# A change to a kernel

A Trainium2 kernel in raw Bass. Each change is traced through the code before it is run; then its result is given, and at the end why.

## The inputs

From the reference program:

~~~python
kernel_name = 'mk_flamingo_gated_d2_seqx_r8_8f09aa'
~~~

The reference program's inputs, by name, type and shape:

~~~text
x: float32 [1, 1024, 128]
ctx_768: float32 [1, 6404, 96]
mask_BxS_bf1: bool [1, 1024]
mask_BxS2_bf1: bool [1, 6404]
g_xattn: float32 [2]
g_ffn: float32 [2]
L0_xattn_Wq: float32 [128, 128]
L0_xattn_Wk: float32 [96, 128]
L0_xattn_Wv: float32 [96, 128]
L0_xattn_W_film_in: float32 [128, 256]
L0_xattn_b_film_in: float32 [256]
L0_xattn_W_film_out: float32 [128, 256]
L0_xattn_b_film_out: float32 [256]
L0_xattn_g_norm_in: float32 [128]
L0_xattn_b_norm_in: float32 [128]
L0_xattn_g_norm_out: float32 [128]
L0_xattn_b_norm_out: float32 [128]
L0_xattn_g_ffn: float32 [128]
L0_xattn_b_ffn: float32 [128]
L0_xattn_W1: float32 [128, 512]
L0_xattn_b1: float32 [512]
L0_xattn_W2: float32 [512, 128]
L0_xattn_b2: float32 [128]
L0_xattn_log_dt: float32 [128]
L0_xattn_A_re: float32 [128, 64]
L0_xattn_A_im: float32 [128, 64]
L0_xattn_C_re: float32 [128, 64]
L0_xattn_C_im: float32 [128, 64]
L0_xattn_D_skip: float32 [128]
L0_xattn_mod_gate: float32 []
L0_ffn_U1: float32 [128, 32]
L0_ffn_V1: float32 [32, 512]
L0_ffn_b1: float32 [512]
L0_ffn_U2: float32 [512, 32]
L0_ffn_V2: float32 [32, 128]
L0_ffn_b2: float32 [128]
L1_xattn_wq: float32 [128, 128]
L1_xattn_bq: float32 [128]
L1_xattn_wk: float32 [96, 128]
L1_xattn_bk: float32 [128]
L1_xattn_wv: float32 [96, 128]
L1_xattn_bv: float32 [128]
L1_xattn_wo: float32 [128, 128]
L1_xattn_bo: float32 [128]
L1_ffn_gate_w: float32 [128, 8]
L1_ffn_gate_b: float32 [8]
L1_ffn_w1: float32 [8, 128, 512]
L1_ffn_b1: float32 [8, 512]
L1_ffn_w2: float32 [8, 512, 128]
L1_ffn_b2: float32 [8, 128]
L1_ffn_ln_g: float32 [128]
L1_ffn_ln_b: float32 [128]
~~~

## The kernel

This version passes the check below. Parts that the changes do not touch are left out, as marked.

~~~python
import numpy as np
import concourse.bass as bass
from concourse import mybir
from contextlib import ExitStack
F32 = mybir.dt.float32
BF16 = mybir.dt.bfloat16
U8 = mybir.dt.uint8
U32 = mybir.dt.uint32
I32 = mybir.dt.int32
ALU = mybir.AluOpType
ACT = mybir.ActivationFunctionType
AX = mybir.AxisListType
P = 128
T = 1024
NT = T // P
TB = 512
NB = T // TB
D = 128
# ... lines 19 to 21 left out
GP = NG * P
GROUP = 512
NGROUP = -(-GP // GROUP)
# ... lines 25 to 27 left out
NS = 64
KTAP = 32
HID = 512
RANK = 32
E = 8
# ... lines 33 to 39 left out
ROUND = 12582912.0
# ... lines 41 to 63 left out
def program(nc, A, whole):
    stage_sems = {}
    stage = [0]
    def S(name):
        if name not in stage_sems:
            stage_sems[name] = nc.alloc_semaphore(name=f"{name}_{stage[0]}")
        return stage_sems[name]
# ... lines 71 to 78 left out
    def sb(ctx, name, shape, dt=F32):
        return ctx.enter_context(nc.sbuf_tensor(name, shape, dt))
    SPARE[:] = [whole.enter_context(nc.semaphore("spare"))]
    V, C, M, PL = nc.vector, nc.scalar, nc.tensor, nc.gpsimd
    dchain = Chain(V, S("dve_chain"))
# ... lines 84 to 86 left out
    ps = whole.enter_context(nc.psum_tensor("ps", [P, 8, 512], F32))
    k1_parts = nc.dram_tensor("k1_parts", [LEVELS, P, GP], BF16).ap()
    v1_rows = nc.dram_tensor("v1_rows", [H1 // 4, P, NG * 4 * VW], F32).ap()
    v0_rows = nc.dram_tensor("v0_rows", [P, NG, D], F32).ap()
    xn_rows = nc.dram_tensor("xn_rows", [P, NT, D], F32).ap()
# ... lines 92 to 101 left out
    quarter = sb(whole, "quarter", [P, 1])
    gt = sb(whole, "gt", [P, 4])
    stats = sb(whole, "stats", [P, NT, 6])
    mv = sb(whole, "mv", [P, NT, 2])
    vare = sb(whole, "vare", [P, NT])
    sdev = sb(whole, "sdev", [P, NT])
    rstd = sb(whole, "rstd", [P, NT])
    c_t = sb(whole, "c_t", [P, NT, D])
    q1_parts = nc.dram_tensor("q1_parts", [LEVELS, P, T], BF16).ap()
    def every_tile(row):
        return row[:, :].unsqueeze(1).to_broadcast([P, NT, D])
    def flat(tile):
        return tile[:, :, :].rearrange("p a b -> p (a b)")
    def ln_stats(src, ready, wait=True):
# ... lines 116 to 126 left out
    def ln_sqrt(count, ready, done):
        C.wait_ge(ready, count)
        C.activation(sdev[:, :], vare[:, :], ACT.Sqrt).then_inc(done, 1)
    def ln_apply(dst, src, done, count, out_sem):
        V.wait_ge(done, count)
        dchain(V.reciprocal(rstd[:, :], sdev[:, :]))
        for t in range(NT):
            V.tensor_scalar(dst[:, t, :], src[:, t, :], mv[:, t, 0:1], rstd[:, t:t + 1],
                            ALU.subtract, ALU.mult).then_inc(out_sem, 1)
# ... lines 136 to 139 left out
    taps = sb(whole, "taps", [P, NT, D])
# ... lines 141 to 144 left out
    with ExitStack() as b1:
        xnT = flat(c_t)
        xn_first = sb(b1, "xn_first", [P, NT, D])
# ... lines 148 to 171 left out
        sh, sn, cs = (small(n) for n in ("sh", "sn", "cs"))
        er, ei, nr, ni, den, t1, t2 = (small(n) for n in ("er", "ei", "nr", "ni", "den", "t1", "t2"))
# ... lines 174 to 179 stand in the diff
        table = lambda name: sb(b1, name, [P, KTAP, D])
        phase, mag, work = table("phase"), table("mag"), table("work")
# ... lines 182 to 190 stand in the diff
            return (7, 0) if i % 2 == 0 else (1, 2)
        STORE_LAG = 3
# ... lines 193 to 196 left out
        with nc.Block() as block:
            @block.sync
            def _(sp):
# ... lines 200 to 206 left out
                for dst, name in ((a_re, "A_re"), (a_im, "A_im"), (c_re, "C_re"), (c_im, "C_im")):
                    sp.dma_start(dst[:, :], A["L0_xattn_" + name]).then_inc(S("s4_in"), 16)
                sp.dma_start(ldt[:, :], A["L0_xattn_log_dt"].rearrange("(p a) -> p a", a=1)).then_inc(S("s4_in"), 16)
                sp.dma_start(steps[:, :], A["steps"].partition_broadcast(P)).then_inc(S("s4_in"), 16)
                sp.dma_start(dskip[:, :], A["L0_xattn_D_skip"].unsqueeze(0)).then_inc(S("s4_in"), 16)
                sp.dma_start(mask_t8[:, :], A["mask_BxS_bf1"].rearrange("o (n p) -> p (o n)", p=P),
                             allow_slow_non_contiguous=True).then_inc(S("mask_t_in"), 16)
                def store(j):
                    wj = width(j)
                    sp.wait_ge(S("k1_h"), j + 1)
                    sp.wait_ge(S("k1_split"), j + 1)
                    sp.dma_start(k1_parts[:, :, j * GROUP:j * GROUP + wj].rearrange("l p g -> p l g"),
                                 kl1[:, j % 2, :, 0:wj]).then_inc(S(f"k1_out{j % 2}"), 16)
                    sp.wait_ge(S("v1_evac"), j + 1)
                    at, n = 4 * j * 4 * VW, wj // P * 4 * VW
                    sp.dma_start(v1_rows[:, :, at:at + n].rearrange("q p x -> p q x"),
                                 v1g[:, j % 2, :, :, :, :].rearrange("p q c h v -> p q (c h v)")[:, :, 0:n])\
                        .then_inc(S(f"v1_out{j % 2}"), 16)
                    sp.wait_ge(S("v0_evac"), j + 1)
# ... lines 226 to 236 stand in the diff
                        sp.wait_ge(S("ctx_pad"), 1)
                        full = (G - i * GROUP) // P
# ... lines 239 to 242 left out
                                     A["ctx_768"][0, G - lastv:G, :]).then_inc(S(f"ctx_in{i % NR}"), 16)
                    else:
# ... lines 245 to 250 stand in the diff
                for r in range(VSLOTS):
                    sp.wait_ge(S(f"v0_out{r}"), 16 * len(range(r, NGROUP, VSLOTS)))
                sp.wait_ge(S("xn_out"), 16)
                for r in range(2):
                    sp.wait_ge(S(f"k1_out{r}"), 16 * stores(NGROUP, r))
                    sp.wait_ge(S(f"v1_out{r}"), 16 * stores(NGROUP, r))
            @block.gpsimd
            def _(pool):
                PL.memset(quarter[:, :], QUARTER).then_inc(S("quarter_ready"), 1)
                PL.memset(mask8[:, :], 0).then_inc(S("mask8_zero"), 1)
                pool.wait_ge(S("mask8_zero"), 1)
                PL.memset(v1g[:, :, :, :, :, DH1:VW].rearrange("p r q c h v -> p (r q c h) v"), 1.0).then_inc(S("v1_ones"), 1)
                pool.wait_ge(S("v1_ones"), 1)
                PL.dma_start(bv1[:, :], A["L1_xattn_bv"].partition_broadcast(P)).then_inc(S("bv_in"), 16)
                PL.dma_start(bk1[:, :], A["L1_xattn_bk"].rearrange("(p a) -> p a", a=1)).then_inc(S("bk_in"), 16)
# ... lines 266 to 280 left out
                for i in range(NGROUP):
                    w, r = width(i), i % 2
                    pool.wait_ge(S("k1_h"), i + 1)
                    pchain(PL.tensor_tensor(res1[:, 0:w], k1f[:, r, 0:w], kl1[:, r, 0, 0:w], ALU.subtract))
                    pchain(PL.tensor_copy(kl1[:, r, 1, 0:w], res1[:, 0:w]))
                    PL.tensor_tensor(kl1[:, r, 2, 0:w], res1[:, 0:w], kl1[:, r, 1, 0:w], ALU.subtract)\
                        .then_inc(S("k1_split"), 1)
                    pool.wait_ge(S("k1_split"), i + 1)
# ... lines 289 to 322 stand in the diff
                act.wait_ge(S("xnT_ps"), 1)
# ... lines 324 to 327 left out
                C.activation(sn[:, :], tau[:, :], ACT.Sin, scale=TURN).then_inc(S("trig_ready"), 1)
                C.activation(sh[:, :], tau[:, :], ACT.Sin, scale=TURN / 2).then_inc(S("trig_ready"), 1)
                act.wait_ge(S("bk_in"), 16)
                for i in range(NGROUP):
# ... lines 332 to 342 left out
                    C.activation(k1f[:, r, 0:w], ps[:, 6, 0:w], ACT.Identity, bias=bk1[:, 0:1]).then_inc(S("k1_evac"), 1)
                    act.wait_ge(S("k1_evac"), i + 1)
# ... lines 345 to 347 left out
                    C.copy(K0[:, i * GROUP:i * GROUP + w], ps[:, 5, 0:w]).then_inc(S("k0_evac"), 1)
# ... lines 349 to 351 left out
                    C.copy(V0[:, i % VSLOTS, 0:w // P, :],
                           ps[:, v_banks(i)[0], 0:w].rearrange("p (c k) -> p c k", k=P)).then_inc(S("v0_evac"), 1)
                    if i == ACT_AT["b_mag"]:
# ... lines 355 to 370 stand in the diff
                    if i == ACT_AT["a_mag2"]:
                        s4_mag(rateA[:, :], HALF_STEPS)
            @block.vector
            def _(dve):
                tt = lambda o, a, b, op: dchain(V.tensor_tensor(o, a, b, op))
                ts = lambda o, a, s1, s2, o1, o2=ALU.bypass: dchain(V.tensor_scalar(o, a, s1, s2, o1, o2))
                a = lambda t: t[:, :]
                over_d = lambda t: t.unsqueeze(1).to_broadcast([P, KTAP, D])
                over_steps = steps[:, :].unsqueeze(2).to_broadcast([P, KTAP, D])
                table_ = lambda t: t[:, :, :]
# ... lines 381 to 388 stand in the diff
                    ts(a(rr), a(a_re), dt[:, 0:1], None, ALU.mult)
                    ts(a(t1), a(a_im), dt[:, 0:1], float(0.5 / np.pi), ALU.mult, ALU.mult)
                    ts(a(t2), a(t1), ROUND, ROUND, ALU.add, ALU.subtract)
                    V.tensor_tensor(a(tau), a(t1), a(t2), ALU.subtract).then_inc(S("tau_ready"), 1)
                    dve.wait_ge(S("tau_ready"), 1)
                    for half in (slice(0, NS), slice(NS, 2 * NS)):
                        V.tensor_copy(rows[:, 0, half], a(rr)).then_inc(S("rate_rows"), 1)
                        V.tensor_copy(rows[:, 1, half], a(tau)).then_inc(S("rate_rows"), 1)
                def s4_roots():
                    ts(a(z), a(rr), -18.0, 1.0 / 16, ALU.max, ALU.mult)
                    ts(a(q), a(z), 1.0 / 9, 1.0, ALU.mult, ALU.add)
                    for k in range(8, 1, -1):
                        dchain(V.scalar_tensor_tensor(a(q), a(z), 1.0 / k, a(q), ALU.mult, ALU.mult))
                        ts(a(q), a(q), 1.0, None, ALU.add)
                    tt(a(e1), a(z), a(q), ALU.mult)
                    for _ in range(4):
                        dchain(V.scalar_tensor_tensor(a(e1), a(e1), 2.0, a(e1), ALU.add, ALU.mult))
                def s4_coefficients():
                    dve.wait_ge(S("trig_ready"), 2)
                    tt(a(t1), a(sh), a(sh), ALU.mult)
                    ts(a(cs), a(t1), -2.0, 1.0, ALU.mult, ALU.add)
                    tt(a(er), a(e1), a(cs), ALU.mult)
                    dchain(V.scalar_tensor_tensor(a(er), a(t1), -2.0, a(er), ALU.mult, ALU.add))
                    dchain(V.scalar_tensor_tensor(a(ei), a(e1), 1.0, a(sn), ALU.add, ALU.mult))
                    tt(a(nr), a(c_re), a(er), ALU.mult)
                    tt(a(t1), a(c_im), a(ei), ALU.mult)
                    tt(a(nr), a(nr), a(t1), ALU.subtract)
                    tt(a(ni), a(c_re), a(ei), ALU.mult)
                    tt(a(t1), a(c_im), a(er), ALU.mult)
                    tt(a(ni), a(ni), a(t1), ALU.add)
                    tt(a(den), a(a_re), a(a_re), ALU.mult)
                    tt(a(t1), a(a_im), a(a_im), ALU.mult)
                    tt(a(den), a(den), a(t1), ALU.add)
                    dchain(V.reciprocal(a(den), a(den)))
                    tt(a(t1), a(nr), a(a_re), ALU.mult)
                    tt(a(t2), a(ni), a(a_im), ALU.mult)
                    tt(a(t1), a(t1), a(t2), ALU.add)
                    tt(a(t1), a(t1), a(den), ALU.mult)
                    tt(a(t2), a(ni), a(a_re), ALU.mult)
                    tt(a(z), a(nr), a(a_im), ALU.mult)
                    tt(a(t2), a(t2), a(z), ALU.subtract)
# ... lines 430 to 436 stand in the diff
                    dchain(V.tensor_copy(rowsT[:, 0:2, :], ps[:, 3, 0:2 * D].rearrange("p (a d) -> p a d", d=D)))
                    ts(a(rateA), rowsT[:, 0, :], float(KTAP), None, ALU.mult)
                    ts(a(turnsA), rowsT[:, 1, :], float(KTAP), None, ALU.mult)
                    ts(work[:, 0, :], a(turnsA), ROUND, ROUND, ALU.add, ALU.subtract)
# ... lines 441 to 456 stand in the diff
                def s4_a_table():
# ... lines 458 to 474 stand in the diff
                s4_rates()
                dve.wait_ge(S("mask_in"), 32)
                dchain(V.tensor_copy(openf[:, :], mask8[:, :]))
# ... lines 478 to 483 stand in the diff
                    w, r = width(i), i % 2
                    if i == NGROUP - 4:
                        dve.wait_ge(S("ctxT_ps"), NGROUP - NR)
                        V.memset(ctx_in[:, (NGROUP - 1) % NR, :, :], 0.0).then_inc(S("ctx_pad"), 1)
                    dve.wait_ge(S("k1_evac"), i + 1)
                    dchain(V.tensor_reduce(kabs[:, i:i + 1], k1f[:, r, 0:w], AX.X, ALU.max, apply_absolute_value=True))
                    V.sem_inc(S("k1_seen"), 1)
# ... lines 491 to 498 left out
                    last.then_inc(S("v1_evac"), 1)
                    if i == DVE_AT["rates"]:
                        s4_rate_tables()
                    if i == DVE_AT["b_turns"]:
                        turns(phase, rowsT[:, 1, :])
                    if i == DVE_AT["b_phases"]:
                        phases(phase, work)
                    if i == DVE_AT["a_turns"]:
# ... lines 507 to 518 stand in the diff
                        s4_a_imag()
                    if i == DVE_AT["a_sum"]:
                        s4_a_sum()
                    if i == DVE_AT["a_table"]:
# ... lines 523 to 525 left out
            def _(pe):
                pe.wait_ge(S("w_in"), 16 * 6)
                pe.wait_ge(S("xn_ready"), NT)
# ... lines 529 to 533 left out
                def turn(i):
                    pe.wait_ge(S(f"ctx_in{i % NR}"), 16 * (i // NR + 1) + (16 if i == NGROUP - 1 else 0))
# ... lines 536 to 541 left out
                for i in range(NGROUP):
# ... lines 543 to 546 left out
                    if i >= 1:
                        pe.wait_ge(S("k0_evac"), i)
                        pe.wait_ge(S("k1_evac"), i)
# ... lines 550 to 553 left out
                    if i >= 2:
                        pe.wait_ge(S("v0_evac"), i - 1)
                        pe.wait_ge(S("v1_evac"), i - 1)
# ... lines 557 to 561 left out
                    if i == PE_AT["rates"]:
                        pe.wait_ge(S("rate_rows"), 4)
                        for k in range(2):
                            last = M.transpose(ps[:, 3, k * D:(k + 1) * D], rows[:, k, :], ident[:, :])
                        last.then_inc(S("rates_ps"), 1)
                    if i == PE_AT["coefficients"]:
                        pe.wait_ge(S("rates_ready"), 1)
                        pe.wait_ge(S("rows_ready"), 1)
# ... lines 570 to 586 stand in the diff
    GCOL = GBANK * 512
    NGRP = -(-G // GCOL)
# ... lines 589 to 618 left out
    BANK_OF, FREE_AT, at, held = [], [], 0, {}
# ... lines 620 to 632 left out
    with ExitStack() as b2:
        srow = sb(b2, "srow", [P, SLOTS, G])
        both = sb(b2, "both", [P, 3, G])
# ... lines 636 to 683 left out
        with nc.Block() as block:
# ... lines 685 to 752 left out
            def _(act):
# ... lines 754 to 776 left out
                def queries(n):
# ... lines 778 to 780 left out
                    rows_ = slice(DH0 * h, DH0 * (h + 1))
# ... lines 782 to 944 left out
    with nc.If(l0_general > 0):
        with ExitStack() as b3:
# ... lines 947 to 960 left out
            with nc.Block() as block:
                @block.gpsimd
                def _(pool):
# ... lines 964 to 967 left out
                    for h in range(H0):
                        rows_ = slice(DH0 * h, DH0 * (h + 1))
# ... lines 970 to 1069 left out
    NF = HID // P
    xn = sb(whole, "xn", [P, NT, D])
    w1 = sb(whole, "w1", [P, HID])
    w2 = sb(whole, "w2", [P, NF, D])
    b1c = sb(whole, "b1c", [P, NF])
# ... lines 1075 to 1098 left out
    def load_lines(sp, quad, keys_in):
        for par in range(2):
            r0 = 64 * par + ROW1
            for pr in range(2):
                sp.dma_start(K1[r0:r0 + LEVELS, quad, pr, :], mask_line[2, :].partition_broadcast(LEVELS)).then_inc(keys_in, 16)
                sp.dma_start(K1[r0 + LEVELS:r0 + LEVELS + 1, quad, pr, :], mask_line[1:2, :]).then_inc(keys_in, 16)
    def load_quad(sp, quad, keys_in, values_in):
        b = quad % 2
        for par in range(2):
            for r, lv in enumerate((0, 1, 2, 0, 1, 0)):
                r0 = 64 * par + DH1 * r
                src = k1_parts[lv].rearrange("(q j a d) g -> q d j a g", j=2, a=2, d=DH1)
                sp.dma_start(K1[r0:r0 + DH1, b, :, :], src[quad, :, :, par, :]).then_inc(keys_in, 16)
# ... lines 1112 to 1115 left out
            sp.dma_start(V1[LEFT * j:LEFT * (j + 1), b, FULL1, 0:VW], v1_rows[quad, 0:LEFT, at:at + VW]).then_inc(values_in, 16)
    with ExitStack() as b5:
# ... lines 1118 to 1124 stand in the diff
        xf = sb(b5, "xf", [P, NT, D])
        spec_x = sb(b5, "spec_x", [P, 2, NT, D])
        spec_k = sb(b5, "spec_k", [P, 2, NT, D])
        prod = sb(b5, "prod", [P, 2, 3, NT, D])
        sum_x = sb(b5, "sum_x", [P, NT, D])
# ... lines 1130 to 1133 left out
        with nc.Block() as block:
            @block.sync
            def _(sp):
                sp.dma_start(xn[:, :, :], xn_rows).then_inc(S("xn_in"), 16)
                sp.dma_start(mg[:, :], A["L0_xattn_mod_gate"].partition_broadcast(P)).then_inc(S("film_in"), 16)
                sp.dma_start(bf[:, 0:2 * D], A["L0_xattn_b_film_in"].partition_broadcast(P)).then_inc(S("film_in"), 16)
# ... lines 1140 to 1151 stand in the diff
                sp.dma_start(gates[:, 2:4], A["g_ffn"].partition_broadcast(P)).then_inc(S("ffn_in"), 16)
                for dst, name in ((u1, "L0_ffn_U1"), (v1w, "L0_ffn_V1"), (v2w, "L0_ffn_V2"), (wq1, "L1_xattn_wq")):
                    sp.dma_start(dst[:, :], A[name]).then_inc(S("ffn_in"), 16)
                sp.dma_start(u2[:, :, :], A["L0_ffn_U2"].rearrange("(f p) r -> p f r", p=P)).then_inc(S("ffn_in"), 16)
                sp.dma_start(b1c7[:, :], A["L0_ffn_b1"].rearrange("(f p) -> p f", p=P),
                             allow_slow_non_contiguous=True).then_inc(S("ffn_in"), 16)
                sp.dma_start(bq1[:, :], A["L1_xattn_bq"].rearrange("(p a) -> p a", a=1)).then_inc(S("ffn_in"), 16)
                sp.dma_start(b2r[:, :], A["L0_ffn_b2"].partition_broadcast(P)).then_inc(S("ffn_in"), 16)
                sp.dma_start(x_sb[:, :, :], A["x"][0].rearrange("(n p) d -> p n d", p=P)).then_inc(S("ffn_in"), 16)
# ... lines 1161 to 1167 stand in the diff
                transpose_tiles(c_t, 0, S("cm_turned"))
                pe.wait_ge(S("dft_in"), 16)
                for part in range(2):
                    for half in range(2):
                        bank = ps[:, 2 + 2 * part + half, :]
                        if half == 0:
                            M.matmul(bank[:, D:4 * D], dft[:, FK0 + part, :], taps[:, 0:3, :], start=True, stop=False,
                                     skip_group_check=True)
                        else:
                            M.matmul(bank, dft[:, FK0 + part, :], taps[:, 3:7, :], start=True, stop=False,
                                     skip_group_check=True)
# ... lines 1179 to 1185 stand in the diff
                    if bank in (2, 3):
                        pe.wait_ge(S("spec_k_ready"), 1)
                    if bank in (4, 5):
                        pe.wait_ge(S("spec_k_ready"), 2)
                    if t >= 6:
                        pe.wait_ge(S("film_read"), t - 5)
                    M.matmul(ps[:, bank, :], cT5[:, t * P:(t + 1) * P], wf[:, :], start=True, stop=True)\
                        .then_inc(S("film_ps"), 1)
                for half in range(2):
                    pe.wait_ge(S("xf_ready"), 4 * half + 4)
                    for part in range(2):
# ... lines 1197 to 1202 stand in the diff
                    for k, table in enumerate((IFS, IFI, IFN)):
                        pe.wait_ge(S("prod_ready"), 3 * n + k + 1)
                        for half in range(2):
                            lo_, hi_ = max(m, 4 * half), 4 * half + 4
# ... lines 1207 to 1215 left out
            def _(act):
                C.dma_start(dft[:, :, :], A["dft"]).then_inc(S("dft_in"), 16)
                C.dma_start(wf[:, 0:2 * D], A["L0_xattn_W_film_in"]).then_inc(S("film_in"), 16)
# ... lines 1219 to 1224 stand in the diff
                C.activation(bf_[:, 1::2, :], bf_[:, 1::2, :], ACT.Identity, scale=mg[:, 0:1]).then_inc(S("film_b"), 1)
                C.activation(bf_[:, 0::2, :], bf_[:, 0::2, :], ACT.Identity, scale=mg[:, 0:1], bias=ones[:, 0:1])\
                    .then_inc(S("film_b"), 1)
                act.wait_ge(S("film_b"), 2)
                act.sem_inc(S("film_w"), 1)
                for part in range(2):
# ... lines 1231 to 1241 stand in the diff
                pool.wait_ge(S("spec_k_ready"), 2)
                PL.tensor_tensor(dif_k[:, :, :], spec_k[:, 1, :, :], spec_k[:, 0, :, :], ALU.subtract).then_inc(S("k_sums"), 1)
                PL.tensor_tensor(sum_k[:, :, :], spec_k[:, 1, :, :], spec_k[:, 0, :, :], ALU.add).then_inc(S("k_sums"), 1)
            @block.vector
            def _(dve):
# ... lines 1247 to 1260 stand in the diff
                        V.tensor_tensor(film[:, t, :, :].rearrange("p a b -> p (a b)"), ps[:, FILM_BANK[t], :], bf[:, :], ALU.add)\
# ... lines 1262 to 1271 stand in the diff
                for r, m in enumerate(reversed(range(NT))):
                    if r % 4 == 0:
# ... lines 1274 to 1278 left out
                    factors = ((sum_x[:, 0:n, :], spec_k[:, 0, m, :]), (spec_x[:, 0, 0:n, :], dif_k[:, m, :]),
                               (spec_x[:, 1, 0:n, :], sum_k[:, m, :]))
# ... lines 1281 to 1295 stand in the diff
                transpose_tiles(xf, 0, S("xfT_ps"))
# ... lines 1297 to 1316 left out
    with ExitStack() as b6:
        hid = sb(b6, "hid", [P, NB, NF, TB])
        yo = sb(b6, "yo", [P, NT, D])
        with nc.Block() as block:
            @block.tensor
            def _(pe):
                for tb in range(NB):
                    for f in range(NF):
                        if tb:
                            pe.wait_ge(S("hid6"), (tb - 1) * NF + f + 1)
                        M.matmul(ps[:, f, :], w1[:, f * P:(f + 1) * P], wT[:, tb * TB:(tb + 1) * TB],
                                 start=True, stop=True).then_inc(S("hid6_ps"), 1)
                for t in range(NT):
                    pe.wait_ge(S("hid6"), (t // 4 + 1) * NF)
# ... lines 1331 to 1338 left out
            def _(act):
                C.activation(gt[:, :], gates[:, :], ACT.Tanh).then_inc(S("gt_ready"), 1)
                for u in range(NB * NF):
                    act.wait_ge(S("hid6_ps"), u + 1)
                    C.activation(hid[:, u // NF, u % NF, :], ps[:, u % NF, :], ACT.Gelu,
                                 bias=b1c[:, u % NF:u % NF + 1]).then_inc(S("hid6"), 1)
# ... lines 1345 to 1365 left out
    with ExitStack() as b7:
# ... lines 1367 to 1378 left out
        with nc.Block() as block:
# ... lines 1380 to 1434 left out
            def _(act):
                act.wait_ge(S("low_ps"), 1)
                C.copy(lowT[:, :], flat(ps[0:RANK, 6:8, :])).then_inc(S("low_sb"), 1)
                for u in range(NB * NF):
                    act.wait_ge(S("hid7_ps"), u + 1)
                    C.activation(hid[:, u // NF, u % NF, :], ps[:, u % NF, :], ACT.Gelu_apprx_tanh,
                                 bias=b1c7[:, u % NF:u % NF + 1]).then_inc(S("hid7"), 1)
# ... lines 1442 to 1450 left out
                half = slice(0, P // 2)
                for j in range(H1 // 2):
                    act.wait_ge(S("q1_turned"), j + 1)
                    C.activation(Q1[half, 2 * j, :], flat(ps[half, 2 * (j % QP):2 * (j % QP) + 2, :]), ACT.Identity,
                                 bias=qline[half, 0:1]).then_inc(S("q1_low"), 1)
            @block.vector
            def _(dve):
# ... lines 1458 to 1476 left out
                half = slice(P // 2, P)
# ... lines 1478 to 1571 left out
    with ExitStack() as b8:
# ... lines 1573 to 1585 left out
        def bank(w, n):
# ... lines 1587 to 1589 left out
        with nc.Block() as block:
# ... lines 1591 to 1600 left out
            def _(pe):
                def scores(w, u):
# ... lines 1603 to 1607 left out
                    for n in range(NBANK * u, NBANK * u + NBANK):
                        g = n // 4
                        for hh in ([n % 4] if g < FULL1 else range(4)):
                            rows_ = slice(64 * (hh % 2), 64 * (hh % 2) + ROWS1)
# ... lines 1612 to 1676 left out
    w1 = sb(moe, "w1m", [P, E, HID])
    w2 = sb(moe, "w2m", [P, E, NF, D])
    b1c = sb(moe, "b1m", [P, E, NF])
# ... lines 1680 to 1683 left out
    with ExitStack() as b9:
# ... lines 1685 to 1687 left out
        on = sb(b9, "on", [P, NT, H1, DH1])
        onT = sb(b9, "onT", [P, T])
        with nc.Block() as block:
            @block.sync
            def _(sp):
# ... lines 1693 to 1699 left out
                for e in range(E):
                    sp.dma_start(b1c[:, e, :], A["L1_ffn_b1"][e].rearrange("(f p) -> p f", p=P),
                                 allow_slow_non_contiguous=True).then_inc(S("moe_in"), 16)
# ... lines 1703 to 1735 left out
            def _(dve):
                for t in range(NT):
                    dve.wait_ge(S("o1T_ps"), t + 1)
                    rows_ = ps[:, t, :].rearrange("p (h v) -> p h v", v=32)
# ... lines 1740 to 1916 left out
~~~

## The check

Each version is built for the chip and then run in the instruction-level simulator with its race detector on. The run must end, and the outputs must be finite and agree with the reference within bounds. A version can fail by a data race, a semaphore race, a deadlock, NaN or inf, wrong values, a read of memory that it has not written, or a refusal by the build. The simulator fills memory that was never written with NaN and refuses most reads of bytes that still belong to an earlier tile.

## Change 1, to the kernel above

~~~diff
--- before.py
+++ after.py
@@ -174,6 +174,8 @@
         rows = sb(b1, "rows", [P, 4, 2 * NS])
         rowsT = sb(b1, "rowsT", [P, 4, D])
         turnsA = sb(b1, "turnsA", [P, D])
+        cos_turn = sb(b1, "cos_turn", [P, 1])
+        cos_angle = sb(b1, "cos_angle", [P, 1])
         rateA = sb(b1, "rateA", [P, D])
         steps = sb(b1, "steps", [P, KTAP])
         dskip = sb(b1, "dskip", [1, D])
@@ -182,9 +184,12 @@
         zb, ua, ub, phaseA = table("zb"), table("ua"), table("ub"), table("phaseA")
         QUARTER = float(np.pi / 2)
         TURN = float(2 * np.pi * (1 - 1e-7))
-        DVE_AT = {"rates": 0, "b_turns": 1, "b_phases": 2, "a_turns": 3, "a_phases": 4, "roots": 5, "b_table": 6,
-                  "coefficients": 7, "a_real": 9, "a_imag": 10, "a_sum": 11, "a_table": 12}
-        ACT_AT = {"b_mag": 1, "b_mag2": 2, "b_abs": 3, "b_trig": 4, "a_abs": 5, "a_first": 6, "a_second": 7, "a_mag": 8, "a_mag2": 9}
+        DVE_AT = {"rates": 0, "b_turns": 1, "b_phases": 2, "a_turns": 3, "a_phases": 4, "b_table": 5,
+                  "a_real": 6, "a_imag": 8, "a_sum": 9, "a_table": 10}
+        ACT_AT = {"b_mag": 1, "b_mag2": 2, "b_trig": 3, "a_first": 5, "a_abs": 6, "a_second": 7, "a_mag": 8, "a_mag2": 9}
+        PE_AT = {"rates": 0, "coefficients": 2}
+        TAP_BANKS = (3, 4, 1, 2, 5, 6, 7, 0)
+        TAPS_PER_BANK = D // len(TAP_BANKS)
         HALF_STEPS = KTAP // 2
         PE_AT = {"rates": 0, "coefficients": 8}
         def v_banks(i):
@@ -226,11 +231,6 @@
                     sp.dma_start(v0_rows[:, 4 * j:4 * j + wj // P, :], V0[:, j % VSLOTS, 0:wj // P, :])\
                         .then_inc(S(f"v0_out{j % VSLOTS}"), 16)
                 for i in range(NGROUP):
-                    if i == STORE_LAG:
-                        sp.wait_ge(S("xn_ready"), NT)
-                        sp.dma_start(xn_rows, xn_first[:, :, :]).then_inc(S("xn_out"), 16)
-                    if i >= STORE_LAG:
-                        store(i - STORE_LAG)
                     if i >= NR:
                         sp.wait_ge(S("ctxT_ps"), i - NR + 1)
                     if i == NGROUP - 1:
@@ -245,6 +245,11 @@
                         sp.dma_start(ctx_in[:, i % NR, :, :],
                                      A["ctx_768"][0, i * GROUP:(i + 1) * GROUP, :]
                                      .rearrange("(c p) d -> p c d", p=P)).then_inc(S(f"ctx_in{i % NR}"), 16)
+                    if i == STORE_LAG:
+                        sp.wait_ge(S("xn_ready"), NT)
+                        sp.dma_start(xn_rows, xn_first[:, :, :]).then_inc(S("xn_out"), 16)
+                    if i >= STORE_LAG:
+                        store(i - STORE_LAG)
                 for i in range(NGROUP - STORE_LAG, NGROUP):
                     store(i)
                 sp.wait_ge(S("mask_out"), 48)
@@ -289,34 +294,23 @@
             @block.scalar
             def _(act):
                 table_ = lambda t: t[:, :, :]
-                def trig(dst, rows_, sine, source):
-                    if sine:
-                        C.activation(dst[rows_, :, :], source[rows_, :, :], ACT.Sin, scale=TURN)\
-                            .then_inc(S("trig_done"), 1)
-                    else:
-                        C.activation(dst[rows_, :, :], work[rows_, :, :], ACT.Sin, scale=-TURN, bias=quarter[rows_, 0:1])\
-                            .then_inc(S("trig_done"), 1)
-                lo, hi = slice(0, NS), slice(NS, P)
                 def s4_mag(rate, first):
                     act.wait_ge(S("rates_ready"), 1)
                     for k in range(first, first + HALF_STEPS):
                         C.activation(mag[:, k, :], rate, ACT.Exp, scale=float(k)).then_inc(S("mag_exp"), 1)
-                def s4_b_abs():
+                def s4_b_trig():
+                    act.wait_ge(S("cos_ready"), 4)
                     act.wait_ge(S("phase_ready"), 1)
-                    C.activation(table_(work), table_(phase), ACT.Abs).then_inc(S("abs_done"), 1)
-                def s4_b_trig():
+                    C.activation(table_(zb), table_(phase), ACT.Sin, scale=-TURN, bias=cos_angle[:, 0:1]).then_inc(S("trig_done"), 1)
+                def s4_a_first():
+                    act.wait_ge(S("phase_ready"), 2)
+                    C.activation(table_(ua), table_(phaseA), ACT.Sin, scale=-TURN, bias=cos_angle[:, 0:1]).then_inc(S("trig_done"), 1)
+                def s4_a_abs():
+                    C.activation(table_(work), table_(phaseA), ACT.Abs, scale=-1.0, bias=cos_turn[:, 0:1]).then_inc(S("abs_done"), 1)
+                def s4_a_second():
                     act.wait_ge(S("quarter_ready"), 1)
                     act.wait_ge(S("abs_done"), 1)
-                    trig(zb, lo, False, phase)
-                    trig(zb, hi, True, phase)
-                def s4_a_abs():
-                    act.wait_ge(S("phase_ready"), 2)
-                    act.wait_ge(S("trig_done"), 2)
-                    C.activation(table_(work), table_(phaseA), ACT.Abs).then_inc(S("abs_done"), 1)
-                def s4_a_trig(dst, cos_rows, sin_rows):
-                    act.wait_ge(S("abs_done"), 2)
-                    trig(dst, cos_rows, False, phaseA)
-                    trig(dst, sin_rows, True, phaseA)
+                    C.activation(table_(ub), table_(work), ACT.Sin, scale=-TURN, bias=quarter[:, 0:1]).then_inc(S("trig_done"), 1)
                 ln_sqrt(1, S("ln_var"), S("ln_sd"))
                 act.wait_ge(S("s4_in"), 16 * 7)
                 C.activation(dt[:, :], ldt[:, :], ACT.Exp).then_inc(S("dt_ready"), 1)
@@ -355,16 +349,14 @@
                         s4_mag(rowsT[:, 0, :], 0)
                     if i == ACT_AT["b_mag2"]:
                         s4_mag(rowsT[:, 0, :], HALF_STEPS)
-                    if i == ACT_AT["b_abs"]:
-                        s4_b_abs()
                     if i == ACT_AT["b_trig"]:
                         s4_b_trig()
                     if i == ACT_AT["a_abs"]:
                         s4_a_abs()
                     if i == ACT_AT["a_first"]:
-                        s4_a_trig(ua, lo, hi)
+                        s4_a_first()
                     if i == ACT_AT["a_second"]:
-                        s4_a_trig(ub, hi, lo)
+                        s4_a_second()
                     if i == ACT_AT["a_mag"]:
                         act.wait_ge(S("zb_ready"), 1)
                         s4_mag(rateA[:, :], 0)
@@ -381,8 +373,9 @@
                 def turns(dst, rates):
                     tt(table_(dst), over_d(rates), over_steps, ALU.mult)
                 def phases(dst, scratch):
-                    ts(table_(scratch), table_(dst), ROUND, ROUND, ALU.add, ALU.subtract)
-                    V.tensor_tensor(table_(dst), table_(dst), table_(scratch), ALU.subtract).then_inc(S("phase_ready"), 1)
+                    ts(table_(scratch), table_(dst), cos_turn[:, 0:1], ROUND, ALU.add, ALU.add)
+                    V.scalar_tensor_tensor(table_(dst), table_(scratch), ROUND, table_(dst), ALU.subtract, ALU.subtract)\
+                        .then_inc(S("phase_ready"), 1)
                 def s4_rates():
                     dve.wait_ge(S("dt_ready"), 1)
                     dve.wait_ge(S("s4_in"), 16 * 7)
@@ -430,7 +423,7 @@
                     tt(a(t2), a(t2), a(den), ALU.mult)
                     for half, sign in ((slice(0, NS), 2.0), (slice(NS, 2 * NS), -2.0)):
                         ts(rows[:, 2, half], a(t1), sign, None, ALU.mult)
-                        ts(rows[:, 3, half], a(t2), -2.0, None, ALU.mult)
+                        ts(rows[:, 3, half], a(t2), sign, None, ALU.mult)
                     V.tensor_copy(dt[:, :], dt[:, :]).then_inc(S("rows_ready"), 1)
                 def s4_rate_tables():
                     dve.wait_ge(S("rates_ps"), 1)
@@ -441,16 +434,16 @@
                     tt(a(turnsA), a(turnsA), work[:, 0, :], ALU.subtract)
                     V.tensor_copy(dt[:, :], dt[:, :]).then_inc(S("rates_ready"), 1)
                 def s4_b_table():
-                    dve.wait_ge(S("trig_done"), 2)
+                    dve.wait_ge(S("trig_done"), 1)
                     dve.wait_ge(S("mag_exp"), KTAP)
                     V.tensor_tensor(table_(zb), table_(zb), table_(mag), ALU.mult).then_inc(S("zb_ready"), 1)
                 def s4_a_real():
                     dve.wait_ge(S("rowsT_ps"), 1)
                     dchain(V.tensor_copy(rowsT[:, 2:4, :], ps[:, 3, 2 * D:4 * D].rearrange("p (a d) -> p a d", d=D)))
-                    dve.wait_ge(S("trig_done"), 4)
+                    dve.wait_ge(S("trig_done"), 2)
                     tt(table_(ua), table_(ua), over_d(rowsT[:, 2, :]), ALU.mult)
                 def s4_a_imag():
-                    dve.wait_ge(S("trig_done"), 6)
+                    dve.wait_ge(S("trig_done"), 3)
                     tt(table_(ub), table_(ub), over_d(rowsT[:, 3, :]), ALU.mult)
                 def s4_a_sum():
                     tt(table_(ua), table_(ua), table_(ub), ALU.add)
@@ -458,17 +451,18 @@
                     dve.wait_ge(S("mag_exp"), 2 * KTAP)
                     V.tensor_tensor(table_(ua), table_(ua), table_(mag), ALU.mult).then_inc(S("ua_ready"), 1)
                 def s4_taps():
-                    for h in range(2):
-                        dve.wait_ge(S("taps_ps"), h + 1)
+                    for b, bank in enumerate(TAP_BANKS):
+                        dve.wait_ge(S("taps_ps"), b + 1)
+                        src = ps[0:KTAP, bank, :].rearrange("p (d m r) -> p m d r", m=NT, r=4)
                         for r in range(4):
-                            src = ps[0:KTAP, 4 * h:4 * h + 4, :].rearrange("p k (d m r) -> p m k d r", m=NT, r=4)
-                            for kk in range(4):
-                                d0 = 64 * h + 16 * kk
-                                V.tensor_copy(taps[KTAP * r:KTAP * (r + 1), :, d0:d0 + 16], src[:, :, kk, :, r])\
-                                    .then_inc(S("taps_ready"), 1)
+                            V.tensor_copy(taps[KTAP * r:KTAP * (r + 1), :, b * TAPS_PER_BANK:(b + 1) * TAPS_PER_BANK],
+                                          src[:, :, :, r]).then_inc(S("taps_ready"), 1)
                     dve.wait_ge(S("taps_ready"), 32)
                     V.tensor_tensor(taps[0:1, 0, :], taps[0:1, 0, :], dskip[0:1, :], ALU.add).then_inc(S("taps_ready"), 1)
                 dchain(V.memset(ones[:, :], 1.0))
+                for tile, value in ((cos_turn, 0.25), (cos_angle, QUARTER)):
+                    V.memset(tile[0:NS, :], value).then_inc(S("cos_ready"), 1)
+                    V.memset(tile[NS:P, :], 0.0).then_inc(S("cos_ready"), 1)
                 dve.wait_ge(S("x_in"), 16)
                 ln_stats(x_first, S("ln_var"))
                 ln_apply(xn_first, x_first, S("ln_sd"), 1, S("xn_ready"))
@@ -478,6 +472,9 @@
                 dchain(V.reduce_sum(opened[:, :], openf[:, :], AX.X))
                 dve.wait_ge(S("mask_t_in"), 16)
                 dchain(V.tensor_copy(mask_t[:, :], mask_t8[:, :]))
+                s4_roots()
+                s4_coefficients()
+                dve.wait_ge(S("cos_ready"), 4)
                 dve.wait_ge(S("bv_in"), 16)
                 dve.wait_ge(S("v1_ones"), 1)
                 for i in range(NGROUP):
@@ -507,12 +504,8 @@
                         turns(phaseA, a(turnsA))
                     if i == DVE_AT["a_phases"]:
                         phases(phaseA, ub)
-                    if i == DVE_AT["roots"]:
-                        s4_roots()
                     if i == DVE_AT["b_table"]:
                         s4_b_table()
-                    if i == DVE_AT["coefficients"]:
-                        s4_coefficients()
                     if i == DVE_AT["a_real"]:
                         s4_a_real()
                     if i == DVE_AT["a_imag"]:
@@ -570,17 +563,22 @@
                         for k in range(2, 4):
                             last = M.transpose(ps[:, 3, k * D:(k + 1) * D], rows[:, k, :], ident[:, :])
                         last.then_inc(S("rowsT_ps"), 1)
-                pe.wait_ge(S("v0_evac"), NGROUP)
-                pe.wait_ge(S("v1_evac"), NGROUP)
-                pe.wait_ge(S("k0_evac"), NGROUP)
-                pe.wait_ge(S("k1_evac"), NGROUP)
                 pe.wait_ge(S("zb_ready"), 1)
                 pe.wait_ge(S("ua_ready"), 1)
-                for d in range(D):
-                    last = M.matmul(ps[0:KTAP, d // 16, (d % 16) * KTAP:(d % 16 + 1) * KTAP],
-                                    zb[:, :, d], ua[:, :, d], start=True, stop=True)
-                    if d % 64 == 63:
-                        last.then_inc(S("taps_ps"), 1)
+                for b, bank in enumerate(TAP_BANKS):
+                    if bank == v_banks(NGROUP - 2)[0]:
+                        pe.wait_ge(S("v0_evac"), NGROUP - 1)
+                        pe.wait_ge(S("v1_evac"), NGROUP - 1)
+                    if bank == 5:
+                        pe.wait_ge(S("k0_evac"), NGROUP)
+                        pe.wait_ge(S("k1_evac"), NGROUP)
+                    if bank == v_banks(NGROUP - 1)[0]:
+                        pe.wait_ge(S("v0_evac"), NGROUP)
+                        pe.wait_ge(S("v1_evac"), NGROUP)
+                    for n in range(TAPS_PER_BANK):
+                        d = b * TAPS_PER_BANK + n
+                        last = M.matmul(ps[0:KTAP, bank, n * KTAP:(n + 1) * KTAP], zb[:, :, d], ua[:, :, d], start=True, stop=True)
+                    last.then_inc(S("taps_ps"), 1)
     NI = H0 * NT
     NBK = -(-GP // 512)
     GBANK = 2
@@ -1118,7 +1116,9 @@
         mg = sb(b5, "mg", [P, 1])
         wf = sb(b5, "wf", [P, HID])
         bf = sb(b5, "bf", [P, HID])
-        rowsb = {n: sb(b5, "row_" + n, [P, D]) for n in ("g_norm_in", "b_norm_in", "g_ffn", "b_ffn")}
+        rowsb = {n: sb(b5, "row_" + n, [P, D]) for n in ("g_norm_in", "b_norm_in")}
+        gbf = sb(b5, "gbf", [P, 2])
+        fold = sb(b5, "fold", [P, 2, D])
         dft = sb(b5, "dft", [P, 9, P])
         cT5 = sb(b5, "cT5", [P, T])
         film = sb(b5, "film", [P, NT, 4, D])
@@ -1140,12 +1140,12 @@
                 sp.dma_start(bf[:, 2 * D:], A["L0_xattn_b_film_out"].partition_broadcast(P)).then_inc(S("film_in"), 16)
                 for n in ("g_norm_in", "b_norm_in"):
                     sp.dma_start(rowsb[n][:, :], A["L0_xattn_" + n].partition_broadcast(P)).then_inc(S("norm_in"), 16)
-                for n in ("g_ffn", "b_ffn"):
-                    sp.dma_start(rowsb[n][:, :], A["L0_xattn_" + n].partition_broadcast(P)).then_inc(S("norm_f"), 16)
-                sp.dma_start(w1[:, :], A["L0_xattn_W1"]).then_inc(S("ffn_in"), 16)
+                for k, n in enumerate(("g_ffn", "b_ffn")):
+                    sp.dma_start(gbf[:, k:k + 1], A["L0_xattn_" + n].rearrange("(p a) -> p a", a=1)).then_inc(S("w1_in"), 16)
+                sp.dma_start(w1[:, :], A["L0_xattn_W1"]).then_inc(S("w1_in"), 16)
                 sp.dma_start(w2[:, :, :], A["L0_xattn_W2"].rearrange("(f p) d -> p f d", p=P)).then_inc(S("ffn_in"), 16)
                 sp.dma_start(b1c[:, :], A["L0_xattn_b1"].rearrange("(f p) -> p f", p=P),
-                             allow_slow_non_contiguous=True).then_inc(S("ffn_in"), 16)
+                             allow_slow_non_contiguous=True).then_inc(S("w1_in"), 16)
                 for n, tile in row6.items():
                     sp.dma_start(tile[:, :], A["L0_xattn_" + n].partition_broadcast(P)).then_inc(S("ffn_in"), 16)
                 sp.dma_start(gates[:, 0:2], A["g_xattn"].partition_broadcast(P)).then_inc(S("ffn_in"), 16)
@@ -1161,7 +1161,7 @@
                 for quad in range(2):
                     load_lines(sp, quad, S("k1_ahead"))
                     load_quad(sp, quad, S("k1_ahead"), S("v1_ahead"))
-                sp.wait_ge(S("ffn_in"), 16 * (8 + 9))
+                sp.wait_ge(S("ffn_in"), 16 * (6 + 9))
             @block.tensor
             def _(pe):
                 pe.wait_ge(S("cm_ready"), NT)
@@ -1179,7 +1179,7 @@
                         last = M.matmul(bank, dft[:, FK1 + part, :], taps[:, 4 * half:4 * half + 4, :],
                                         start=False, stop=True, skip_group_check=True)
                     last.then_inc(S("spec_k_ps"), 1)
-                pe.wait_ge(S("film_w"), 2)
+                pe.wait_ge(S("film_folded"), 1)
                 pe.wait_ge(S("cT5_ready"), 1)
                 for t in range(NT):
                     bank = FILM_BANK[t]
@@ -1197,6 +1197,11 @@
                         last = M.matmul(ps[:, SPECX_BANK[half] + part, :], dft[:, FX + part, :],
                                         xf[:, 4 * half:4 * half + 4, :], start=True, stop=True)
                     last.then_inc(S("spec_x_ps"), 1)
+                pe.wait_ge(S("film_read"), NT)
+                pe.wait_ge(S("w1_in"), 16 * 4)
+                for f in range(NF):
+                    last = M.matmul(ps[:, 6, f:f + 1], w1[:, f * P:(f + 1) * P], gbf[:, 1:2], start=True, stop=True)
+                last.then_inc(S("b1_ps"), 1)
                 pe.wait_ge(S("spec_k_ready"), 2)
                 started = [False, False]
                 for n, m in enumerate(reversed(range(NT))):
@@ -1219,6 +1224,7 @@
                 C.dma_start(wf[:, 2 * D:], A["L0_xattn_W_film_out"]).then_inc(S("film_in"), 16)
                 act.wait_ge(S("cm_turned"), 1)
                 C.copy(cT5[:, :], flat(ps[:, 0:2, :])).then_inc(S("cT5_ready"), 1)
+                ln_sqrt(1, S("ln_in_var"), S("ln_in_sd"))
                 act.wait_ge(S("film_in"), 16 * 5)
                 bf_ = bf[:, :].rearrange("p (k d) -> p k d", d=D)
                 C.activation(wf[:, :], wf[:, :], ACT.Identity, scale=mg[:, 0:1]).then_inc(S("film_w"), 1)
@@ -1231,11 +1237,12 @@
                     act.wait_ge(S("spec_k_ps"), part + 1)
                     C.copy(spec_k[:, part, :, :].rearrange("p b c -> p (b c)"), flat(ps[:, 2 + 2 * part:4 + 2 * part, :]))\
                         .then_inc(S("spec_k_ready"), 1)
-                ln_sqrt(1, S("ln_in_var"), S("ln_in_sd"))
                 for half in range(2):
                     act.wait_ge(S("spec_x_ps"), half + 1)
                     C.copy(spec_x[:, :, 4 * half:4 * half + 4, :].rearrange("p a b c -> p a (b c)"),
                            ps[:, SPECX_BANK[half]:SPECX_BANK[half] + 2, :]).then_inc(S("spec_x_ready"), 1)
+                act.wait_ge(S("b1_ps"), 1)
+                C.activation(w1[:, :], w1[:, :], ACT.Identity, scale=gbf[:, 0:1]).then_inc(S("w1_scaled"), 1)
                 ln_sqrt(1, S("ln_f_var"), S("ln_f_sd"))
             @block.gpsimd
             def _(pool):
@@ -1247,14 +1254,20 @@
                 for t in range(NT):
                     V.tensor_scalar(c_t[:, t, :], c_t[:, t, :], mask_t[:, t:t + 1], None, ALU.mult).then_inc(S("cm_ready"), 1)
                 dve.wait_ge(S("xn_in"), 16)
+                w = lambda t: t[:, :, :]
                 ln_stats(xn, S("ln_in_var"))
-                ln_apply(xf, xn, S("ln_in_sd"), 1, S("xl_ready"))
-                dve.wait_ge(S("xl_ready"), NT)
                 dve.wait_ge(S("norm_in"), 32)
-                w = lambda t: t[:, :, :]
-                dchain(V.tensor_tensor(w(xf), w(xf), every_tile(rowsb["g_norm_in"]), ALU.mult))
-                dchain(V.tensor_tensor(w(xf), w(xf), every_tile(rowsb["b_norm_in"]), ALU.add))
                 dve.wait_ge(S("film_w"), 2)
+                for k, tile in enumerate((wf, bf)):
+                    V.tensor_tensor(fold[:, k, :], tile[:, 0:D], rowsb["b_norm_in"][:, :], ALU.mult).then_inc(S("fold_a"), 1)
+                dve.wait_ge(S("fold_a"), 2)
+                for k, tile in enumerate((wf, bf)):
+                    V.tensor_tensor(tile[:, 0:D], tile[:, 0:D], rowsb["g_norm_in"][:, :], ALU.mult).then_inc(S("fold_b"), 1)
+                    V.tensor_tensor(tile[:, D:2 * D], tile[:, D:2 * D], fold[:, k, :], ALU.add).then_inc(S("fold_b"), 1)
+                dve.wait_ge(S("fold_b"), 4)
+                dve.sem_inc(S("film_folded"), 1)
+                dve.wait_ge(S("ln_in_sd"), 1)
+                dchain(V.reciprocal(rstd[:, :], sdev[:, :]))
                 for t in range(NT + 2):
                     if t < NT:
                         dve.wait_ge(S("film_ps"), t + 1)
@@ -1262,10 +1275,12 @@
                             .then_inc(S("film_read"), 1)
                     if 1 <= t <= NT:
                         dve.wait_ge(S("film_read"), t)
-                        V.tensor_tensor(xf[:, t - 1, :], xf[:, t - 1, :], film[:, t - 1, 0, :], ALU.mult).then_inc(S("xf_scaled"), 1)
+                        V.scalar_tensor_tensor(xf[:, t - 1, :], xn[:, t - 1, :], mv[:, t - 1, 0:1], film[:, t - 1, 0, :],
+                                               ALU.subtract, ALU.mult).then_inc(S("xf_scaled"), 1)
                     if t >= 2:
                         dve.wait_ge(S("xf_scaled"), t - 1)
-                        V.tensor_tensor(xf[:, t - 2, :], xf[:, t - 2, :], film[:, t - 2, 1, :], ALU.add).then_inc(S("xf_ready"), 1)
+                        V.scalar_tensor_tensor(xf[:, t - 2, :], xf[:, t - 2, :], rstd[:, t - 2:t - 1], film[:, t - 2, 1, :],
+                                               ALU.mult, ALU.add).then_inc(S("xf_ready"), 1)
                 dve.wait_ge(S("film_read"), NT)
                 dchain(V.tensor_tensor(film[:, :, 3, :], film[:, :, 3, :], w(xn), ALU.add))
                 dve.wait_ge(S("k_sums"), 2)
@@ -1281,15 +1296,13 @@
                     for k, (xs, ks) in enumerate(factors):
                         V.tensor_tensor(prod[:, r % 2, k, 0:n, :], xs, ks.unsqueeze(1).to_broadcast([P, n, D]), ALU.mult)\
                             .then_inc(S("prod_ready"), 1)
+                dve.wait_ge(S("b1_ps"), 1)
+                dchain(V.tensor_tensor(b1c[:, :], b1c[:, :], ps[:, 6, 0:NF], ALU.add))
                 dve.wait_ge(S("prod_used"), NT)
                 dchain(V.tensor_tensor(w(xt), ps[:, 0:2, :].rearrange("p a (b d) -> p (a b) d", d=D), film[:, :, 2, :], ALU.mult))
                 dchain(V.tensor_tensor(w(xt), w(xt), film[:, :, 3, :], ALU.add))
                 ln_stats(xt, S("ln_f_var"))
                 ln_apply(xf, xt, S("ln_f_sd"), 1, S("xl_ready"))
-                dve.wait_ge(S("xl_ready"), 2 * NT)
-                dve.wait_ge(S("norm_f"), 32)
-                dchain(V.tensor_tensor(w(xf), w(xf), every_tile(rowsb["g_ffn"]), ALU.mult))
-                dchain(V.tensor_tensor(w(xf), w(xf), every_tile(rowsb["b_ffn"]), ALU.add))
         with nc.Block() as block:
             @block.tensor
             def _(pe):
~~~

### Trace

1. The hunks, in order.
 - b1 tiles: `cos_turn` and `cos_angle`, both [P,1].
 - Schedules: new `DVE_AT` and `ACT_AT`, a first `PE_AT`, `TAP_BANKS`, `TAPS_PER_BANK` = 16. The context line `PE_AT = {"rates": 0, "coefficients": 8}` stays below.
 - sync: `store(i - STORE_LAG)` goes after load i.
 - scalar: trig becomes three full-tile Sin plus one Abs; `trig_done` reaches 3, `abs_done` 1.
 - vector: `phases` rewritten, row 3 sign, wait counts, taps copies by bank, `cos_ready` memsets; roots and coefficients move before the loop.
 - PE: taps written per bank behind split waits.
 - b5: g/b of norm_in folded into `wf`, `bf`; g/b of ffn folded into `w1`, `b1c` through PSUM bank 6; semaphores `w1_in`, `film_folded`, `fold_a`, `fold_b`, `b1_ps`, `w1_scaled`; `ffn_in` total 15.

2. Which `PE_AT` holds? The later assignment wins, so coefficients run at PE trip 8. DVE trip 6 runs `s4_a_real`, whose `dve.wait_ge(S("rowsT_ps"), 1)` needs PE trip 8. Is that a cycle?
 - PE trip 8 waits `k0_evac` and `k1_evac` >= 8, given by ACT trip 7, and `v0_evac`, `v1_evac` >= 7.
 - `last.then_inc(S("v1_evac"), 1)` of DVE trip 6 stands before the `DVE_AT` tests, so 7 is reached before the block.
 - ACT trip 7 writes `k1f[:, 1]`, last read in group 5; DVE trip 5 is finished. Its table step, `s4_a_second`, waits `abs_done` 1, given at ACT trip 6.
 - The sync loads: load 8 precedes store(5), load 9 precedes store(6). store(6) needs `v1_evac` 7, `v0_evac` 7 and `k1_split` 7, all reachable while DVE sits in trip 6.
 - `rates_ready` comes at DVE trip 0 and `rows_ready` before the loop.
 The printed lines show slack of exactly one trip and no cycle. Who evacuates the transposed context (lines 332 to 342, 491 to 498, 543 to 546) is left out; if DVE trip 7 did it, this would hang.

3. Other cross waits. DVE 2 gives `phase_ready` 1 for ACT 3; DVE 4 gives 2 for ACT 5. DVE 5 needs `trig_done` 1 (ACT 3) and `mag_exp` 32 (ACT 1, 2). ACT 8 needs `zb_ready` (DVE 5). DVE 8 needs `trig_done` 3 (ACT 7). DVE 10 needs `mag_exp` 64 (ACT 8, 9). Each points to an earlier or equal trip. `s4_coefficients` before the loop waits `trig_ready` 2, which ACT gives before its own loop, after `tau_ready` from `s4_rates`. No loop forms there.

4. Does load before store starve a slot? Load i waits `ctxT_ps` >= i-NR+1. Stores through i-4 are already issued by then. An evacuation of group g into a two-slot tile needs the store of g-2; the turn of group i-NR lies behind groups well before i-2. For the last load `ctx_pad` comes at the start of DVE trip NGROUP-4, with stores through NGROUP-5 issued. Closed by those counts.

5. Trig values. With c = 0.25 on the low half and 0 on the high half, `phases` stores round(x+c) - x = -f. `Sin(scale=-TURN, bias=cos_angle)` gives sin(2πf + π/2) = cos on the low rows and sin on the high rows, as zb and ua had. The angle stays within ±π since f+c lies within ±0.5. For ub, `work` = |f+c|, and sin(π/2 - 2π|f+c|) = cos(2π(f+c)): -sin on low rows, cos on high. The old low rows were +sin with factor -2; `ts(rows[:, 3, half], a(t2), sign, ...)` now gives +2 low and -2 high. The products agree.

6. Races on the tables. `work` as DVE scratch is last read by the second op of `phases(phase, work)`, covered by `phase_ready`; ACT has waited for 2 before `s4_a_abs`. `ub` as scratch is covered by the same 2. ACT reads `cos_turn` after `cos_ready` 4 in `s4_b_trig`, DVE after its own wait before the loop; both halves of both tiles are memset. The Trainium skill says ACT is strict FIFO and the `trig_done` and `abs_done` waits carry the data. `quarter_ready` is waited before ub. Operands are fp32 with one [P,1] pointer each: legal.

7. Taps. Banks 3 and 4 carry no new wait. `rowsT` reads of bank 3 precede `ua_ready`. Bank 4's user is in left-out lines. Banks 1, 2 are guarded by `v0_evac`/`v1_evac` NGROUP-1 when NGROUP is odd; when even, the NGROUP wait is what fires at bank 1, which is stronger. Banks 5, 6 wait for all K evacuations, 7 and 0 for all V. Within a bank each matmul is its own group at disjoint columns, so `start=True` clearing bits (PSUM page of the Trainium skill) loses nothing. DVE reads bank b after `taps_ps` b+1 while PE writes a different bank. The copy is [32,8,16] on both sides; 8 banks × 4 = 32 increments match `taps_ready` 32.

8. Film fold. (LN·g + b)·s + h = (xn-mean)·rstd·(g s) + (b s + h). `fold` = first columns times b, after `film_w` 2. `fold_a` 2 precedes the in-place product; `fold_b` 4 precedes `film_folded`, on which PE reads `wf`. `bf` carries the 1+ term already through `bias=ones`. The `ln_in_sd` wait implies vare and mv are complete; `rstd` is chained before use. `xf` parts are ordered by `xf_scaled` and the `film_read` wait. The moved `ln_sqrt` depends only on DVE work that waits on nothing later from ACT.

9. FFN fold. `w1_in` counts two gbf loads, w1, b1c: 64 = 16*4. PE computes W1ᵀ b_ffn into bank 6 after `film_read` NT; ACT scales w1 by gbf column 0 only after `b1_ps`, so the unscaled weight is what was multiplied. DVE adds bank 6 into `b1c` after `b1_ps`: one PSUM input, legal. `ffn_in` drops from 17 to 15 as w1 and b1c leave. `ln_apply` into xf follows `prod_used` NT; its transposes lie in the next Block. Does spec_x use bank 6? `SPECX_BANK` is left out; film uses 2 to 5 and the product banks are 0 and 1, and the guard on `film_read` fits bank 6 being a film bank only. Nothing printed contradicts it.

10. Space: b5 loses two 512-byte rows and gains `fold` (1024 bytes) and `gbf` (8); b1 gains 8. The growth is small and the total cannot be formed.

11. Weighing. No printed fault. The riskiest point is `s4_a_real` at DVE 6 against the surviving `PE_AT` of 8; `last.then_inc(S("v1_evac"), 1)` before the table steps closes it with one trip to spare. Next is bank 6. The forecast is a pass, with a hang as the main alternative.

Verdict before the run: it passes the check (chance of passing: 66 in 100).

### Result

The version passed the check. It also gave the right result on a Trainium2 chip.

## Why change 1 passed

A near version failed with a data race:

~~~text
RaceCondition: Serialization hazard (Pool instruction with Q7 core 4 writing SBUF partitions 64-79 then Pool instruction with Q7 core 0 writing SBUF partitions 64-79): the earlier instruction is Pool instruction #5 and engine Pool is only synchronized with Pool instructions through #4 when the current instruction issues; two Q7 cores both reading, or both writing, the same 16 SBUF partitions at the same time can corrupt data and hang the Pool engine (seen on trn2 hardware). Make the Pool engine wait for the earlier instruction's completion before it issues the current one.
Earlier instruction:
[cut]
~~~

From that version to this one:

~~~diff
--- before.py
+++ after.py
@@ -263,7 +263,4 @@
             def _(pool):
                 PL.memset(quarter[:, :], QUARTER).then_inc(S("quarter_ready"), 1)
-                for tile, value in ((cos_turn, 0.25), (cos_angle, QUARTER)):
-                    PL.memset(tile[0:NS, :], value).then_inc(S("quarter_ready"), 1)
-                    PL.memset(tile[NS:P, :], 0.0).then_inc(S("quarter_ready"), 1)
                 PL.memset(mask8[:, :], 0).then_inc(S("mask8_zero"), 1)
                 pool.wait_ge(S("mask8_zero"), 1)
@@ -303,5 +300,5 @@
                         C.activation(mag[:, k, :], rate, ACT.Exp, scale=float(k)).then_inc(S("mag_exp"), 1)
                 def s4_b_trig():
-                    act.wait_ge(S("quarter_ready"), 5)
+                    act.wait_ge(S("cos_ready"), 4)
                     act.wait_ge(S("phase_ready"), 1)
                     C.activation(table_(zb), table_(phase), ACT.Sin, scale=-TURN, bias=cos_angle[:, 0:1]).then_inc(S("trig_done"), 1)
@@ -312,4 +309,5 @@
                     C.activation(table_(work), table_(phaseA), ACT.Abs, scale=-1.0, bias=cos_turn[:, 0:1]).then_inc(S("abs_done"), 1)
                 def s4_a_second():
+                    act.wait_ge(S("quarter_ready"), 1)
                     act.wait_ge(S("abs_done"), 1)
                     C.activation(table_(ub), table_(work), ACT.Sin, scale=-TURN, bias=quarter[:, 0:1]).then_inc(S("trig_done"), 1)
@@ -463,4 +461,7 @@
                     V.tensor_tensor(taps[0:1, 0, :], taps[0:1, 0, :], dskip[0:1, :], ALU.add).then_inc(S("taps_ready"), 1)
                 dchain(V.memset(ones[:, :], 1.0))
+                for tile, value in ((cos_turn, 0.25), (cos_angle, QUARTER)):
+                    V.memset(tile[0:NS, :], value).then_inc(S("cos_ready"), 1)
+                    V.memset(tile[NS:P, :], 0.0).then_inc(S("cos_ready"), 1)
                 dve.wait_ge(S("x_in"), 16)
                 ln_stats(x_first, S("ln_var"))
@@ -474,5 +475,5 @@
                 s4_roots()
                 s4_coefficients()
-                dve.wait_ge(S("quarter_ready"), 5)
+                dve.wait_ge(S("cos_ready"), 4)
                 dve.wait_ge(S("bv_in"), 16)
                 dve.wait_ge(S("v1_ones"), 1)
~~~

The place most likely to break was the filling of `cos_turn` and `cos_angle`, each written as two partition halves. The near version did this on Pool, after `PL.memset(quarter[:, :], QUARTER)`, with increments on `quarter_ready` but no Pool wait between the memsets.

Pool cores are counted from the operand's start partition. A memset of `tile[NS:P, :]` starts at 64, so core 0 writes 64-79; one starting at 0 over 128 partitions has core 4 there. That fits the message's pair: likely the `quarter` memset, then an upper-half memset. The message is cut and names neither. The rule comes from the message: Pool must wait for the earlier instruction's completion. The Trainium skill's GPSIMD page agrees that consecutive Pool instructions are no barrier between cores.

This version issues the fills as `V.memset(tile[NS:P, :], 0.0).then_inc(S("cos_ready"), 1)` and its lower-half twin, so Pool has no write starting at 64 among the printed lines. Two tiles times two halves give 4 increments. `act.wait_ge(S("cos_ready"), 4)` and `dve.wait_ge(S("cos_ready"), 4)` stand before the first readers, so all halves are written. No run of the near version on a chip is shown; the message says the hazard was seen on trn2 hardware.

The trace in hindsight. The forecast was right. Step 6 came nearest to deciding it: both halves memset, and `cos_ready` 4 awaited. It never asked which engine could safely write partition halves.

Step 2, "slack of exactly one trip", and step 11, "one trip to spare", are false. PE trip 8 needs `v1_evac` 7, and DVE trip 6 gives the seventh just before its table step: no trip is spare.

Step 9's "film uses 2 to 5" is unsupported and clashes with its own "bank 6 being a film bank": the reuse wait `film_read` t - 5 from t = 6 fits six banks; `FILM_BANK` is not printed.

Steps 2, 4, 7 and 9 rested partly on left-out lines. The pass settles those hang and bank 6 doubts for this version.

To carry over. When a change adds constant fills over part of the partitions, check on Pool which Q7 cores write each 16 partitions, counted from the operand's start partition, and whether Pool waits between two instructions whose cores differ there. When the fills sit on another engine, check that every reader waits for all the halves.
